# A change to a kernel

A Trainium2 kernel in raw Bass for eight cores. Each change is traced through the code before it is run; then its result is given, and at the end why.

## The inputs

From the reference program:

~~~python
kernel_name = 'mk_seq_postln_d1_jaxref_1024_6d45a6'
def setup_inputs(seed: int = 0):
    np.random.seed(seed)
    _w = jnp.asarray
    def _L0_attn_setup():
        import jax, jax.numpy as jnp
        import numpy as np
        B, S, D = (4, 2048, 1024)
        key = jax.random.key(seed)
        k1, k2 = jax.random.split(key)
        x = jax.random.normal(k1, (B, S, D), dtype=jnp.float32)
        W = jax.random.normal(k2, (2 * D, D), dtype=jnp.float32) * 0.02
        return {'x': x, 'W': W}
    _L0_attn_in = _L0_attn_setup()
    def _L0_ffn_setup():
        import jax, jax.numpy as jnp
        import numpy as np
        D_IN, D_HID = (1024, 4096)
        def _ternary(key, shape):
            return jax.random.randint(key, shape, -1, 2).astype(jnp.float32)
        def _tlin(x, w, s):
            return jnp.einsum('bsi,oi->bso', x, w) * s
        key = jax.random.key(seed)
        ks = jax.random.split(key, 12)
        inv = lambda fan: 1.0 / np.sqrt(fan).astype(np.float32)
        return {'x': jax.random.normal(ks[0], (4, 2048, D_IN), dtype=jnp.float32), 'w1_w': _ternary(ks[1], (D_HID, D_IN)), 'w1_s': jax.random.uniform(ks[2], (D_HID,), dtype=jnp.float32) * inv(D_IN), 'w2_w': _ternary(ks[3], (D_HID, D_IN)), 'w2_s': jax.random.uniform(ks[4], (D_HID,), dtype=jnp.float32) * inv(D_IN), 'h1_w': _ternary(ks[5], (D_HID, D_HID)), 'h1_s': jax.random.uniform(ks[6], (D_HID,), dtype=jnp.float32) * inv(D_HID), 'h2_w': _ternary(ks[7], (D_HID, D_HID)), 'h2_s': jax.random.uniform(ks[8], (D_HID,), dtype=jnp.float32) * inv(D_HID), 'w3_w': _ternary(ks[9], (D_IN, D_HID)), 'w3_s': jax.random.uniform(ks[10], (D_IN,), dtype=jnp.float32) * inv(D_HID)}
    _L0_ffn_in = _L0_ffn_setup()
    _d = {
        "L0_attn_x": _L0_attn_in["x"],
        "L0_attn_W": _L0_attn_in["W"],
        "L0_ffn_w1_w": _L0_ffn_in["w1_w"],
        "L0_ffn_w1_s": _L0_ffn_in["w1_s"],
        "L0_ffn_w2_w": _L0_ffn_in["w2_w"],
        "L0_ffn_w2_s": _L0_ffn_in["w2_s"],
        "L0_ffn_h1_w": _L0_ffn_in["h1_w"],
        "L0_ffn_h1_s": _L0_ffn_in["h1_s"],
        "L0_ffn_h2_w": _L0_ffn_in["h2_w"],
        "L0_ffn_h2_s": _L0_ffn_in["h2_s"],
        "L0_ffn_w3_w": _L0_ffn_in["w3_w"],
        "L0_ffn_w3_s": _L0_ffn_in["w3_s"],
    }
    _x0 = _d["L0_attn_x"]
    _d["L0_attn_x"] = jax.random.normal(jax.random.fold_in(jax.random.key(seed), 1), (2, 8192, 1024), dtype=_x0.dtype)
    del _x0
    return _d
~~~

## The kernel

This version passes the check below. Parts that the changes do not touch are left out, as marked.

~~~python
import ml_dtypes
import numpy as np
import concourse.bass as bass
import concourse.mybir as mybir
from concourse.bass_utils import run_bass_kernel_spmd
F32 = mybir.dt.float32
BF16 = mybir.dt.bfloat16
Act = mybir.ActivationFunctionType
Alu = mybir.AluOpType
AX = mybir.AxisListType
D = 1024
S = 8192
NSLOT = 16
NEG_BIG = -3.0e38
TAB_LNEXP = 6
TAB_SILU = 18
TAB_GELU = 10
KB1 = 1024
ITEMS = [[m for m in range(NSLOT) if m >= 2 * j] for j in range(8)]
PAIRS = [(j, m) for j, ms in enumerate(ITEMS) for m in ms]
NPAIR = len(PAIRS)
LAST_PAIR = [max(p for p in range(NPAIR) if PAIRS[p][0] == j) for j in range(8)]
FIRST = [j == 0 for j, m in PAIRS]
DIAG = [j == m // 2 for j, m in PAIRS]
HALVES = [1 if (DIAG[p] and PAIRS[p][1] % 2 == 0) else 2 for p in range(NPAIR)]
PREV = [max([q for q in range(p) if PAIRS[q][1] == PAIRS[p][1]], default=-1) for p in range(NPAIR)]
UPD = [sum(not f for f in FIRST[:p]) for p in range(NPAIR + 1)]
FIN = [sum(DIAG[:p]) for p in range(NPAIR + 1)]
FINAL_PAIR = [p for p in range(NPAIR) if DIAG[p]]
PIECES = ([("xq", 0, 0), ("wk", 0), ("wk", 1), ("xq", 0, 1), ("wk", 2), ("wk", 3)]
# ... lines 31 to 33 left out
NX = len(PIECES)
PIECES += [x for t in range(2) for x in (
    [("up", t, c) for c in range(32)]
    + [("h", t, g, sc, ch) for g in range(2) for sc in range(8) for ch in range(8)]
    + [("dn", t, oh, ch) for oh in range(2) for ch in range(8)])]
AT = {x: n for n, x in enumerate(PIECES)}
PER_T = 32 + 128 + 16
NLD = 8
NWB = 9
NEGM_C, ALPHA_C, RS_C = 0, NPAIR, 2 * NPAIR
NMT_C = 3 * NPAIR
L_C = NMT_C + 4
LINV_C = L_C + 16
BN_C = LINV_C + 16
MV_C = BN_C + 12 * 8
LNV_C = MV_C + 2 * 16
RSTD_C = LNV_C + 16
NB_C = RSTD_C + 16
EPS_C = NB_C + 16
ST_COLS = 512
SCL_O = 0
ST_O = 512
IDF_O = ST_O + 4 * ST_COLS
IDB_O = IDF_O + 512
DM_O = IDB_O + 256
S3_O = DM_O + 1024
RQ_O = S3_O + 4096
A_O = RQ_O + 32 * KB1
B_O = A_O + 64 * KB1
C_O = B_O + 64 * KB1
C2_O = C_O + 24 * KB1
END_O = C_O + 4 * KB1 * NWB
class KB:
    def __init__(self):
        nc = bass.Bass("TRN2", target_bir_lowering=False)
        self.nc = nc
        def din(name, shape, dtype=F32):
            return nc.dram_tensor(name, shape, dtype, kind="ExternalInput").ap()
# ... lines 72 to 75 left out
        self.d_wk = din("wk", [4, 128, 2, 1024])
        self.d_wv = din("wv", [4, 128, 2, 1024])
        self.d_up = din("wblk", [32, 128, 2, 8, 128])
        self.d_h = (din("h1t", [8, 8, 128, 4, 512]), din("h2t", [8, 8, 128, 4, 512]))
        self.d_dn = din("w3t", [2, 8, 128, 4, 512])
        self.d_scl = din("scales", [128, 4, 32])
        self.d_s3 = din("s3bl", [128, 1024])
        self.d_id = din("identf", [128, 128])
        self.d_dm = din("dmaskin", [128, 512], BF16)
        self.outd = nc.dram_tensor("out", [NSLOT, 128, 1024], F32, kind="ExternalOutput").ap()
        self.d_x1 = nc.dram_tensor("x1scr", [128, 8, 1024], BF16, kind="Internal").ap()
        self.ps = nc.alloc_psum_tensor("ps", [128, 4096], F32).ap()
        self.pst = []
        for b in range(4, 8):
            nc.psum_base = b
            self.pst.append(nc.alloc_psum_tensor(f"pst{b}", [128, 1024], BF16).ap())
        arena = nc.alloc_sbuf_tensor("arena", [128, END_O], mybir.dt.uint8)
        base = nc.lookup_mloc(arena).addr
        def at(name, off, shape, dtype):
            return nc.alloc_sbuf_tensor_at(name, shape, dtype, offset=base + off).ap()
        self.scl = at("scl", SCL_O, [128, 4, 32], F32)
        self.st = at("stats", ST_O, [128, ST_COLS], F32)
        self.idf = at("idf", IDF_O, [128, 128], F32)
        self.idb = at("idb", IDB_O, [128, 128], BF16)
        self.dm = at("dm", DM_O, [128, 512], BF16)
        self.s3 = at("s3", S3_O, [128, 1024], F32)
        self.eps4 = self.st[:, EPS_C:EPS_C + 1]
        self.eps1 = self.st[:, EPS_C + 1:EPS_C + 2]
        self.qp = at("qp", RQ_O, [128, 16, 8, 128], BF16)
        self.px = at("px", RQ_O, [128, 16, 1024], BF16)
        self.x1 = at("x1", RQ_O, [128, 16, 1024], BF16)
# ... lines 107 to 110 left out
        self.xqt = [at(f"xqt{i}", A_O + (16 + 4 * i) * KB1, [128, 1024], F32) for i in range(2)]
        self.y = [at(f"y{i}", A_O + (24 + 4 * i) * KB1, [128, 1024], F32) for i in range(3)]
        self.pxt = [at(f"pxt{i}", A_O + (36 + 2 * i) * KB1, [128, 8, 128], BF16) for i in range(2)]
        self.afm = at("afm", A_O, [128, 32, 1024], BF16)
        self.rxt = [at(f"rxt{i}", B_O + 16 * i * KB1, [128, 8, 512], BF16) for i in range(4)]
        self.rxk = [at(f"rxk{i}", B_O + (16 * i + 8) * KB1, [128, 4, 1024], BF16) for i in range(4)]
        self.x1fm = at("x1fm", B_O, [128, 8, 1024], BF16)
        self.x1fs = at("x1fs", B_O + 16 * KB1, [128, 8, 1024], BF16)
        self.z = at("z", B_O + 16 * KB1, [128, 8, 1024], F32)
        self.s1t = [at(f"s1t{i}", B_O + (48 + 4 * i) * KB1, [128, 1024], F32) for i in range(2)]
        self.bfm = at("bfm", B_O, [128, 32, 1024], BF16)
        self.psb = [at(f"psb{i}", C2_O + 2 * i * KB1, [128, 1024], BF16) for i in range(3)]
        self.ptb = [at(f"ptb{i}", C2_O + (6 + 2 * i) * KB1, [128, 1024], BF16) for i in range(2)]
        self.wb = [at(f"wb{i}", C_O + 4 * i * KB1, [128, 2048], BF16) for i in range(NWB)]
        names = (
            "small eps cast_id ld0 ld1 ld2 ld3 ld4 ld5 ld6 ld7 q_mm q_ev_a q_ev_v "
            "s_mm t_mm o_mm rmax negm alpha expd pt_ev acc lsum linv norm "
            "xq_ld0 xq_ld1 f_t f_pt f_mm f_y f_bn f_mv f_lnv f_rstd f_nb f_x1 xt_mm xt_ev stash x1_ld "
            "up_mm silu gate h_mm gelu dn_mm z_mul z_add z_bn z_mv z_lnv z_rstd z_nb z_out store").split()
        self.s = {n: nc.alloc_semaphore(name=n) for n in names}
    def load_table(self, e, idx):
        e.add_instruction(mybir.InstLoadActFuncSet(
            name=self.nc.get_next_instruction_name(), act_func_set_id=idx, ins=[], outs=[]))
    def col(self, c, n=1):
        return self.st[:, c:c + n]
    def piece(self, x):
# ... lines 137 to 147 left out
        if k == "up":
            return self.d_up[x[2]].rearrange("p w a f -> p (w a f)")
        if k == "h":
            return self.d_h[x[2]][x[3], x[4]].rearrange("p a f -> p (a f)")
        return self.d_dn[x[2], x[3]].rearrange("p a f -> p (a f)")
    def wait_cast(self, e, x):
        n = AT[x]
        e.wait_ge(self.s[f"ld{n % NLD}"], 16 * (n // NLD + 1))
    def wait_weight_used(self, e, w):
        s = self.s
        x = PIECES[NX + w]
        if x[0] == "up":
            e.wait_ge(s["up_mm"], 2 * (32 * x[1] + x[2] + 1))
        elif x[0] == "h":
            e.wait_ge(s["h_mm"], 4 * (128 * x[1] + 64 * x[2] + 8 * x[3] + x[4] + 1))
        else:
            e.wait_ge(s["dn_mm"], 8 * (16 * x[1] + 8 * x[2] + x[3] + 1))
    def sync_program(self, e):
        s = self.s
        e.dma_start(out=self.idf[:], in_=self.d_id).then_inc(s["small"], 16)
        e.dma_start(out=self.dm[:], in_=self.d_dm).then_inc(s["small"], 16)
        e.dma_start(out=self.scl[:], in_=self.d_scl).then_inc(s["small"], 16)
        e.dma_start(out=self.s3[:], in_=self.d_s3).then_inc(s["small"], 16)
        e.wait_ge(s["stash"], 16)
        e.wait_ge(s["h_mm"], 4 * 128)
        e.dma_start(out=self.x1fm[:], in_=self.d_x1).then_inc(s["x1_ld"], 16)
    def gpsimd_program(self, e):
        s = self.s
        for n, x in enumerate(PIECES):
            src = self.piece(x)
            if n >= NLD:
                e.wait_ge(s[f"ld{n % NLD}"], 16 * (n // NLD))
            k = x[0]
            if k == "wk":
                dst = self.wkb[:, 2 * x[1]:2 * x[1] + 2, :]
                src = src.rearrange("p (a f) -> p a f", a=2)
            elif k == "xq":
                dst = self.xqb[:, 4 * x[2]:4 * x[2] + 4, 512 * x[1]:512 * x[1] + 512]
                src = src.rearrange("p (a f) -> p a f", a=4)
            elif k == "xt":
                dst = self.rxt[x[1] % 4][:, 4 * x[2]:4 * x[2] + 4, :]
                src = src.rearrange("p (a f) -> p a f", a=4)
                if x[1] >= 4:
                    e.wait_ge(s["s_mm"], LAST_PAIR[x[1] // 2 - 2] + 1)
            elif k == "xk":
                dst = self.rxk[x[1] % 4][:, 2 * x[2]:2 * x[2] + 2, :]
                src = src.rearrange("p (a f) -> p a f", a=2)
                if x[1] >= 4:
                    e.wait_ge(s["o_mm"], LAST_PAIR[x[1] // 2 - 2] + 1)
            elif k == "wv":
                e.wait_ge(s["norm"], 4)
                dst = self.wvb[:, 2 * x[1]:2 * x[1] + 2, :]
                src = src.rearrange("p (a f) -> p a f", a=2)
            else:
                w = n - NX
                if 6 <= w < NWB:
                    e.wait_ge(s["o_mm"], NPAIR)
                elif w >= NWB:
                    self.wait_weight_used(e, w - NWB)
                dst = self.wb[w % NWB][:]
            e.dma_start(out=dst, in_=src).then_inc(s[f"ld{n % NLD}"], 16)
    def scores(self, e, p):
        s, ps = self.s, self.ps
        j, m = PAIRS[p]
        b0 = 2 * (p % 2)
        if p == 0:
            e.wait_ge(s["q_ev_a"], 16)
            e.wait_ge(s["q_ev_v"], 16)
            e.wait_ge(s["cast_id"], 1)
        if p >= 2:
            e.wait_ge(s["expd"], p - 1)
        for h in range(HALVES[p]):
            self.wait_cast(e, ("xt", 2 * j + h, 1))
            masked = DIAG[p] and h == HALVES[p] - 1
            for dk in range(8):
                i = e.matmul(ps[:, (b0 + h) * 512:(b0 + h + 1) * 512], self.qp[:, m, dk, :],
                             self.rxt[(2 * j + h) % 4][:, dk, :], start=(dk == 0), stop=(dk == 7 and not masked))
            if masked:
                i = e.matmul(ps[:, (b0 + h) * 512:(b0 + h + 1) * 512], self.idb[:], self.dm[:],
                             start=False, stop=True)
        i.then_inc(s["s_mm"], 1)
# ... lines 229 to 238 left out
        s, ps = self.s, self.ps
# ... lines 240 to 246 left out
        for oh in range(2):
# ... lines 248 to 270 left out
    def tensor_program(self, e):
        s, ps = self.s, self.ps
# ... lines 273 to 318 left out
        for t in range(2):
            for c in range(32):
                g = 32 * t + c
                self.wait_cast(e, ("up", t, c))
                if c == 0 and t == 0:
                    e.wait_ge(s["xt_ev"], 8)
                    e.wait_ge(s["f_y"], NSLOT)
                elif c == 0:
                    e.wait_ge(s["x1_ld"], 16)
                    e.wait_ge(s["z_mul"], 12)
                elif c == 1 and t == 0:
                    for m in range(12, 16):
                        self.x1_transposes(e, m)
                    e.wait_ge(s["xt_ev"], 16)
                    e.wait_ge(s["f_pt"], 16)
                elif c == 1:
                    e.wait_ge(s["z_mul"], 16)
                else:
                    e.wait_ge(s["silu"], g - 1)
                    e.wait_ge(s["gate"], g - 1)
                wt = self.wb[(t * PER_T + c) % NWB].rearrange("p (w a f) -> p w a f", w=2, a=8)
                for w in range(2):
                    for dd in range(8):
                        for th in range(2):
                            b = 4 * (c % 2) + 2 * w + th
                            i = e.matmul(ps[:, b * 512:(b + 1) * 512], wt[:, w, dd, :],
                                         self.x1fm[:, dd, th * 512:(th + 1) * 512], start=(dd == 0), stop=(dd == 7))
                    i.then_inc(s["up_mm"], 1)
            for g in range(2):
                src = (self.afm, self.bfm)[g]
                for sc in range(8):
                    for ch in range(8):
                        self.wait_cast(e, ("h", t, g, sc, ch))
                        wt = self.wb[(t * PER_T + 32 + g * 64 + sc * 8 + ch) % NWB].rearrange("p (a f) -> p a f", a=4)
                        if sc == 0 and g == 0:
                            e.wait_ge(s["gate"], 32 * t + min(32, 4 * ch + 4) if ch < 7 else 32 * (t + 1))
                        if sc == 0 and g == 1:
                            e.wait_ge(s["gelu"], 64 * t + 4 * ch + 4)
                        for c4 in range(4):
                            if ch == 0:
                                if sc == 0 and g == 0:
                                    e.wait_ge(s["silu"], 32 * (t + 1) - (1 if c4 < 2 else 0))
                                    e.wait_ge(s["gate"], 32 * (t + 1) - (1 if c4 < 2 else 0))
                                else:
                                    e.wait_ge(s["gelu"], 64 * t + 32 * g + 4 * (sc - 1) + c4 + 1)
                            for dl in range(4):
                                for th in range(2):
                                    b = c4 * 2 + th
                                    i = e.matmul(ps[:, b * 512:(b + 1) * 512], wt[:, dl, c4 * 128:(c4 + 1) * 128],
                                                 src[:, ch * 4 + dl, th * 512:(th + 1) * 512],
                                                 start=(ch == 0 and dl == 0), stop=(ch == 7 and dl == 3))
                            i.then_inc(s["h_mm"], 1)
            for oh in range(2):
                for ch in range(8):
                    self.wait_cast(e, ("dn", t, oh, ch))
                    wt = self.wb[(t * PER_T + 160 + oh * 8 + ch) % NWB].rearrange("p (a f) -> p a f", a=4)
                    if oh == 0:
                        e.wait_ge(s["gelu"], 64 * t + 32 + 4 * ch + 4)
                    for tc in range(8):
                        if ch == 0 and oh == 0:
                            e.wait_ge(s["gelu"], 64 * t + 32 + 28 + tc // 2 + 1)
                        elif ch == 0:
                            e.wait_ge(s["z_mul"], 16 * t + tc + 1)
                        for dl in range(4):
                            i = e.matmul(ps[:, tc * 512:(tc + 1) * 512],
                                         self.afm[:, ch * 4 + dl, tc * 128:(tc + 1) * 128], wt[:, dl, :],
                                         start=(ch == 0 and dl == 0), stop=(ch == 7 and dl == 3))
                        i.then_inc(s["dn_mm"], 1)
    def vector_program(self, e):
        s, ps = self.s, self.ps
        e.memset(self.eps4, 2.5e-6).then_inc(s["eps"], 1)
        e.memset(self.eps1, 1.0e-5).then_inc(s["eps"], 1)
        e.wait_ge(s["small"], 16 * 4)
        e.tensor_copy(out=self.idb[:], in_=self.idf[:]).then_inc(s["cast_id"], 1)
        for qc in range(4):
            for i in (1, 3, 5, 7):
# ... lines 395 to 457 left out
        for t in range(2):
            for c in range(32):
                g = 32 * t + c
                b = 4 * (c % 2) + 2
                e.wait_ge(s["silu"], g + 1)
                e.wait_ge(s["up_mm"], 2 * g + 2)
                if c == 0 and t == 0:
                    e.wait_ge(s["f_x1"], NSLOT)
                    e.wait_ge(s["f_pt"], NSLOT)
                elif c == 0:
                    e.wait_ge(s["dn_mm"], 128)
                e.scalar_tensor_tensor(out=self.afm[:, c, :], in0=ps[:, b * 512:(b + 2) * 512],
                                       scalar=self.scl[:, 1, c:c + 1], in1=self.s1t[g % 2][:],
                                       op0=Alu.mult, op1=Alu.mult).then_inc(s["gate"], 1)
            for oh in range(2):
                for tc in range(8):
                    k = 16 * t + 8 * oh + tc
                    zz = self.z[:, tc, oh * 512:(oh + 1) * 512]
                    e.wait_ge(s["dn_mm"], 128 * t + 64 * oh + 56 + tc + 1)
                    e.tensor_mul(out=zz, in0=ps[:, tc * 512:(tc + 1) * 512],
                                 in1=self.s3[:, oh * 512:(oh + 1) * 512]).then_inc(s["z_mul"], 1)
                    e.wait_ge(s["z_mul"], k + 1)
                    e.tensor_add(out=zz, in0=zz, in1=self.x1[:, 8 * t + tc, oh * 512:(oh + 1) * 512]
                                 ).then_inc(s["z_add"], 1)
                    bn = BN_C + 12 * tc
                    e.wait_ge(s["z_add"], k + 1)
                    e.bn_stats(out=self.col(bn + 6 * oh, 6), in_=zz).then_inc(s["z_bn"], 1)
                    if oh == 1:
                        e.wait_ge(s["z_bn"], k + 1)
                        e.bn_aggr(out=self.col(MV_C + 2 * tc, 2), in_=self.col(bn, 12)).then_inc(s["z_mv"], 1)
            for gq in range(2):
# ... lines 489 to 501 left out
    def load_rows(self, e, m):
        s = self.s
        if m < 2:
            e.wait_ge(s["norm"], 9 + m)
        else:
            e.wait_ge(s["f_y"], m - 1)
        e.dma_start(out=self.xqt[m % 2][:], in_=self.d_xqtok[m]).then_inc(s[f"xq_ld{m % 2}"], 16)
# ... lines 509 to 516 left out
    def result_rows(self, e, t, q):
        s = self.s
        if q % 4 == 0:
            e.wait_ge(s["z_nb"], 2 * t + q // 4 + 1)
        zz = self.z[:, q, :]
        e.activation(out=zz, in_=zz, func=Act.Identity, scale=self.col(RSTD_C + q),
                     bias=self.col(NB_C + q)).then_inc(s["z_out"], 1)
        e.wait_ge(s["z_out"], 8 * t + q + 1)
        e.dma_start(out=self.outd[8 * t + q], in_=zz).then_inc(s["store"], 16)
    def scalar_program(self, e):
        s, ps = self.s, self.ps
# ... lines 528 to 577 left out
        for t in range(2):
            for c in range(32):
                g = 32 * t + c
                b = 4 * (c % 2)
                if t == 0 and c == 0:
                    self.silu(e, t, c)
                    for m in range(12, 16):
                        self.x1_copy(e, m)
                    e.wait_ge(s["xt_ev"], NSLOT)
                    e.dma_start(out=self.d_x1, in_=self.x1fs[:]).then_inc(s["stash"], 16)
                    continue
                self.silu(e, t, c)
                if t == 1 and c < 8:
                    self.result_rows(e, 0, c)
            self.load_table(e, TAB_GELU)
            for g in range(2):
                dst = (self.bfm, self.afm)[g]
                if g == 0 and t == 0:
                    e.wait_ge(s["stash"], 16)
                elif g == 0:
                    e.wait_ge(s["store"], 16 * 8)
                for sc in range(8):
                    for c4 in range(4):
                        r = sc * 4 + c4
                        e.wait_ge(s["h_mm"], 4 * (128 * t + 64 * g + 8 * sc + 7) + c4 + 1)
                        e.activation(out=dst[:, r, :], in_=ps[:, c4 * 1024:(c4 + 1) * 1024], func=Act.Gelu,
                                     scale=self.scl[:, 2 + g, r:r + 1]).then_inc(s["gelu"], 1)
            self.load_table(e, TAB_LNEXP)
            for gq in range(2):
                var = self.st[:, MV_C + 8 * gq:MV_C + 8 * gq + 8].rearrange("p (a b) -> p a b", b=2)[:, :, 1]
                e.wait_ge(s["z_mv"], 8 * t + 4 * gq + 4)
                e.activation(out=self.col(LNV_C + 4 * gq, 4), in_=var, func=Act.Ln, bias=self.eps1
                             ).then_inc(s["z_lnv"], 1)
                e.wait_ge(s["z_lnv"], 2 * t + gq + 1)
                e.activation(out=self.col(RSTD_C + 4 * gq, 4), in_=self.col(LNV_C + 4 * gq, 4), func=Act.Exp,
# ... lines 613 to 616 left out
            if t == 0:
                self.load_table(e, TAB_SILU)
        e.wait_ge(s["store"], 16 * NSLOT)
    def silu(self, e, t, c):
        s, ps = self.s, self.ps
        g = 32 * t + c
        b = 4 * (c % 2)
        e.wait_ge(s["up_mm"], 2 * g + 1)
        if g >= 2:
            e.wait_ge(s["gate"], g - 1)
        if t == 1 and c < 2:
            e.wait_ge(s["h_mm"], 4 * 128)
        e.activation(out=self.s1t[g % 2][:], in_=ps[:, b * 512:(b + 2) * 512], func=Act.Silu,
                     scale=self.scl[:, 0, c:c + 1]).then_inc(s["silu"], 1)
    def x1_copy(self, e, m):
        s = self.s
        dst = self.x1fm if m < 8 else self.x1fs
        e.wait_ge(s["xt_mm"], m + 1)
        e.copy(out=dst[:, :, (m % 8) * 128:(m % 8 + 1) * 128],
               in_=self.pst[m % 2].rearrange("p (a f) -> p a f", a=8)).then_inc(s["xt_ev"], 1)
# ... lines 637 to 639 left out
            def _(e):
                self.sync_program(e)
            @block.gpsimd
            def _(e):
                self.gpsimd_program(e)
            @block.tensor
            def _(e):
                self.tensor_program(e)
            @block.vector
            def _(e):
                self.vector_program(e)
            @block.scalar
            def _(e):
                self.scalar_program(e)
        return self.nc
def _rows(c):
    return ((4 * np.arange(16) + c)[:, None] * 128 + np.arange(128)[None, :]).reshape(-1)
def _stage_inputs(inp):
    f32 = np.float32
    def arr(name):
        return np.ascontiguousarray(np.asarray(inp[name]), dtype=f32)
    def lay(a, shape, perm):
        return np.ascontiguousarray(a.reshape(shape).transpose(perm))
    x = arr("L0_attn_x")
    W = arr("L0_attn_W")
    wk = lay(W[:D], (4, 2, 128, 1024), (0, 2, 1, 3))
    wv = lay(np.ascontiguousarray(W[D:].T), (4, 2, 128, 1024), (0, 2, 1, 3))
    w1, w2 = arr("L0_ffn_w1_w"), arr("L0_ffn_w2_w")
    wblk = np.ascontiguousarray(
        np.stack([w1.reshape(32, 128, 8, 128), w2.reshape(32, 128, 8, 128)], axis=1).transpose(0, 4, 1, 3, 2))
    h1t = lay(arr("L0_ffn_h1_w"), (8, 512, 8, 4, 128), (0, 2, 4, 3, 1))
    h2t = lay(arr("L0_ffn_h2_w"), (8, 512, 8, 4, 128), (0, 2, 4, 3, 1))
    w3t = lay(arr("L0_ffn_w3_w"), (2, 512, 8, 4, 128), (0, 2, 4, 3, 1))
    scales = np.ascontiguousarray(np.stack(
        [arr(n).reshape(32, 128).T for n in ("L0_ffn_w1_s", "L0_ffn_w2_s", "L0_ffn_h1_s", "L0_ffn_h2_s")], axis=1))
    s3bl = np.ascontiguousarray(np.broadcast_to(arr("L0_ffn_w3_s")[None, :], (128, 1024)))
    identf = np.eye(128, dtype=f32)
# ... lines 677 to 681 left out
    for core in range(8):
# ... lines 683 to 687 left out
        dmsk = np.where(kk <= c * 128 + i, f32(0.0), f32(NEG_BIG)).astype(ml_dtypes.bfloat16)
        in_maps.append(dict(
            xqfm=xqfm, xkt=keys[b]["xkt"], xk=keys[b]["xk"], xqtok=xq.reshape(16, 128, 1024), wk=wk, wv=wv,
            wblk=wblk, h1t=h1t, h2t=h2t, w3t=w3t, scales=scales, s3bl=s3bl, identf=identf, dmaskin=dmsk))
    return in_maps
_NC_CACHE = {}
def _get_nc():
    if "nc" not in _NC_CACHE:
        _NC_CACHE["nc"] = KB().build()
    return _NC_CACHE["nc"]
# ... lines 698 to 702 left out
    for core in range(8):
# ... lines 704 to 707 left out
~~~

## The check

Each version is built for the chip and then run in the instruction-level simulator with its race detector on. The run must end, and the outputs must be finite and agree with the reference within bounds. A version can fail by a data race, a semaphore race, a deadlock, NaN or inf, wrong values, a read of memory that it has not written, or a refusal by the build. The simulator fills memory that was never written with NaN and refuses most reads of bytes that still belong to an earlier tile. The race detector takes semaphore waits and drains, with what follows from them, as order. Queue order serves between TensorE's matmuls and transposes, except in the row-tile case below; on another engine it does not order a compute instruction's write after an earlier compute instruction's read, whatever the distance. It also counts as data races, when nothing orders them, two engines on one PSUM bank and 32-partition quadrant, reads included; two matmuls from different row tiles of one tiling mode into one bank and quadrant; and two Pool instructions in which different Q7 cores both read or both write the same 16 partitions, the cores being counted from each operand's start partition. A wait on an engine's compute instruction covers its earlier compute instructions. Most reads of SBUF or PSUM bytes last written under another tensor's name are refused, padding included.

## Change 1, to the kernel above

~~~diff
--- before.py
+++ after.py
@@ -34,12 +34,12 @@
 NX = len(PIECES)
 PIECES += [x for t in range(2) for x in (
     [("up", t, c) for c in range(32)]
-    + [("h", t, g, sc, ch) for g in range(2) for sc in range(8) for ch in range(8)]
+    + [("h", t, g, i, q) for g in range(2) for i in range(16) for q in range(4)]
     + [("dn", t, oh, ch) for oh in range(2) for ch in range(8)])]
 AT = {x: n for n, x in enumerate(PIECES)}
 PER_T = 32 + 128 + 16
 NLD = 8
-NWB = 9
+NRAW = 3
 NEGM_C, ALPHA_C, RS_C = 0, NPAIR, 2 * NPAIR
 NMT_C = 3 * NPAIR
 L_C = NMT_C + 4
@@ -50,19 +50,24 @@
 RSTD_C = LNV_C + 16
 NB_C = RSTD_C + 16
 EPS_C = NB_C + 16
-ST_COLS = 512
+ST_COLS = (EPS_C + 2 + 7) // 8 * 8
+M5, M4, M3, M2, M1, M7, M6 = range(7)
+W_FORM = [("add", 2), ("raw", 1), ("raw", 2), ("add", 0), ("add", 1), ("sub", 1), ("sub", 0)]
+PLACE = [(0, 1, 2, 3), (0, 4, 5, 3)]
+A12, A11, A22, A21 = range(4)
+A_FORM = [("raw", A22), ("sub", 1), ("sub", 0), ("raw", A11), ("add", 1), ("add", 2), ("add", 0)]
+SUB_AT = [max(2 * i + 2, 10 + i) for i in range(16)]
 SCL_O = 0
 ST_O = 512
-IDF_O = ST_O + 4 * ST_COLS
-IDB_O = IDF_O + 512
-DM_O = IDB_O + 256
-S3_O = DM_O + 1024
-RQ_O = S3_O + 4096
+IDB_O = ST_O + 4 * ST_COLS
+RQ_O = IDB_O + 256
 A_O = RQ_O + 32 * KB1
 B_O = A_O + 64 * KB1
 C_O = B_O + 64 * KB1
-C2_O = C_O + 24 * KB1
-END_O = C_O + 4 * KB1 * NWB
+W_O = C_O + 16 * KB1
+SUM_O = W_O + 4 * KB1 * NRAW
+TMP_O = SUM_O + 10 * KB1
+END_O = TMP_O + 6 * KB1
 class KB:
     def __init__(self):
         nc = bass.Bass("TRN2", target_bir_lowering=False)
@@ -76,7 +81,7 @@
         self.d_wk = din("wk", [4, 128, 2, 1024])
         self.d_wv = din("wv", [4, 128, 2, 1024])
         self.d_up = din("wblk", [32, 128, 2, 8, 128])
-        self.d_h = (din("h1t", [8, 8, 128, 4, 512]), din("h2t", [8, 8, 128, 4, 512]))
+        self.d_h = (din("h1t", [16, 4, 128, 4, 4, 128]), din("h2t", [16, 4, 128, 4, 4, 128]))
         self.d_dn = din("w3t", [2, 8, 128, 4, 512])
         self.d_scl = din("scales", [128, 4, 32])
         self.d_s3 = din("s3bl", [128, 1024])
@@ -84,6 +89,7 @@
         self.d_dm = din("dmaskin", [128, 512], BF16)
         self.outd = nc.dram_tensor("out", [NSLOT, 128, 1024], F32, kind="ExternalOutput").ap()
         self.d_x1 = nc.dram_tensor("x1scr", [128, 8, 1024], BF16, kind="Internal").ap()
+        self.d_x1r = nc.dram_tensor("x1rows", [128, NSLOT, 1024], BF16, kind="Internal").ap()
         self.ps = nc.alloc_psum_tensor("ps", [128, 4096], F32).ap()
         self.pst = []
         for b in range(4, 8):
@@ -95,10 +101,7 @@
             return nc.alloc_sbuf_tensor_at(name, shape, dtype, offset=base + off).ap()
         self.scl = at("scl", SCL_O, [128, 4, 32], F32)
         self.st = at("stats", ST_O, [128, ST_COLS], F32)
-        self.idf = at("idf", IDF_O, [128, 128], F32)
         self.idb = at("idb", IDB_O, [128, 128], BF16)
-        self.dm = at("dm", DM_O, [128, 512], BF16)
-        self.s3 = at("s3", S3_O, [128, 1024], F32)
         self.eps4 = self.st[:, EPS_C:EPS_C + 1]
         self.eps1 = self.st[:, EPS_C + 1:EPS_C + 2]
         self.qp = at("qp", RQ_O, [128, 16, 8, 128], BF16)
@@ -111,22 +114,30 @@
         self.xqt = [at(f"xqt{i}", A_O + (16 + 4 * i) * KB1, [128, 1024], F32) for i in range(2)]
         self.y = [at(f"y{i}", A_O + (24 + 4 * i) * KB1, [128, 1024], F32) for i in range(3)]
         self.pxt = [at(f"pxt{i}", A_O + (36 + 2 * i) * KB1, [128, 8, 128], BF16) for i in range(2)]
-        self.afm = at("afm", A_O, [128, 32, 1024], BF16)
+        self.hid = at("hid", A_O, [128, 6, 16, 512], BF16)
         self.rxt = [at(f"rxt{i}", B_O + 16 * i * KB1, [128, 8, 512], BF16) for i in range(4)]
         self.rxk = [at(f"rxk{i}", B_O + (16 * i + 8) * KB1, [128, 4, 1024], BF16) for i in range(4)]
         self.x1fm = at("x1fm", B_O, [128, 8, 1024], BF16)
         self.x1fs = at("x1fs", B_O + 16 * KB1, [128, 8, 1024], BF16)
-        self.z = at("z", B_O + 16 * KB1, [128, 8, 1024], F32)
-        self.s1t = [at(f"s1t{i}", B_O + (48 + 4 * i) * KB1, [128, 1024], F32) for i in range(2)]
-        self.bfm = at("bfm", B_O, [128, 32, 1024], BF16)
-        self.psb = [at(f"psb{i}", C2_O + 2 * i * KB1, [128, 1024], BF16) for i in range(3)]
-        self.ptb = [at(f"ptb{i}", C2_O + (6 + 2 * i) * KB1, [128, 1024], BF16) for i in range(2)]
-        self.wb = [at(f"wb{i}", C_O + 4 * i * KB1, [128, 2048], BF16) for i in range(NWB)]
+        self.x1r = at("x1r", B_O + 16 * KB1, [128, 8, 1024], BF16)
+        self.fadd = at("fadd", B_O + 32 * KB1, [128, 3, 16, 512], BF16)
+        self.fsub = at("fsub", RQ_O, [128, 2, 16, 512], BF16)
+        self.z = at("z", RQ_O, [128, 8, 1024], F32)
+        self.psb = [at(f"psb{i}", C_O + 2 * i * KB1, [128, 1024], BF16) for i in range(3)]
+        self.ptb = [at(f"ptb{i}", C_O + (6 + 2 * i) * KB1, [128, 1024], BF16) for i in range(2)]
+        self.dm = at("dm", C_O + 10 * KB1, [128, 512], BF16)
+        self.idf = at("idf", C_O + 11 * KB1, [128, 128], F32)
+        self.wb = [at(f"wb{i}", W_O + 4 * i * KB1, [128, 2048], BF16) for i in range(NRAW)]
+        self.wadd = [at(f"wadd{i}", SUM_O + 5 * i * KB1, [128, 3, 4, 128], BF16) for i in range(2)]
+        self.wsub = [at(f"wsub{i}", SUM_O + (5 * i + 3) * KB1, [128, 2, 4, 128], BF16) for i in range(2)]
+        self.tmp = [at(f"tmp{i}", TMP_O + 2 * i * KB1, [128, 512], F32) for i in range(3)]
+        self.s1t = [at(f"s1t{i}", TMP_O + 6 * KB1 - (8 - 4 * i) * KB1, [128, 1024], F32) for i in range(2)]
+        self.s3 = at("s3", SUM_O, [128, 1024], F32)
         names = (
             "small eps cast_id ld0 ld1 ld2 ld3 ld4 ld5 ld6 ld7 q_mm q_ev_a q_ev_v "
             "s_mm t_mm o_mm rmax negm alpha expd pt_ev acc lsum linv norm "
-            "xq_ld0 xq_ld1 f_t f_pt f_mm f_y f_bn f_mv f_lnv f_rstd f_nb f_x1 xt_mm xt_ev stash x1_ld "
-            "up_mm silu gate h_mm gelu dn_mm z_mul z_add z_bn z_mv z_lnv z_rstd z_nb z_out store").split()
+            "xq_ld0 xq_ld1 f_t f_pt f_mm f_y f_bn f_mv f_lnv f_rstd f_nb f_x1 xt_mm xt_ev stash rows_st late "
+            "up_mm silu gate fadd0 fsub0 fadd1 fsub1 wsum h_mm copied comb gelu dn_mm z_mul z_add z_bn z_mv z_lnv z_rstd z_nb z_out store").split()
         self.s = {n: nc.alloc_semaphore(name=n) for n in names}
     def load_table(self, e, idx):
         e.add_instruction(mybir.InstLoadActFuncSet(
@@ -148,7 +159,7 @@
         if k == "up":
             return self.d_up[x[2]].rearrange("p w a f -> p (w a f)")
         if k == "h":
-            return self.d_h[x[2]][x[3], x[4]].rearrange("p a f -> p (a f)")
+            return self.d_h[x[2]][x[3], x[4]].rearrange("p b k f -> p (b k f)")
         return self.d_dn[x[2], x[3]].rearrange("p a f -> p (a f)")
     def wait_cast(self, e, x):
         n = AT[x]
@@ -159,7 +170,7 @@
         if x[0] == "up":
             e.wait_ge(s["up_mm"], 2 * (32 * x[1] + x[2] + 1))
         elif x[0] == "h":
-            e.wait_ge(s["h_mm"], 4 * (128 * x[1] + 64 * x[2] + 8 * x[3] + x[4] + 1))
+            e.wait_ge(s["h_mm"], 7 * (128 * x[1] + 64 * x[2] + 4 * x[3] + x[4] + 1))
         else:
             e.wait_ge(s["dn_mm"], 8 * (16 * x[1] + 8 * x[2] + x[3] + 1))
     def sync_program(self, e):
@@ -167,10 +178,19 @@
         e.dma_start(out=self.idf[:], in_=self.d_id).then_inc(s["small"], 16)
         e.dma_start(out=self.dm[:], in_=self.d_dm).then_inc(s["small"], 16)
         e.dma_start(out=self.scl[:], in_=self.d_scl).then_inc(s["small"], 16)
-        e.dma_start(out=self.s3[:], in_=self.d_s3).then_inc(s["small"], 16)
+        for m in range(NSLOT):
+            e.wait_ge(s["f_x1"], m + 1)
+            e.dma_start(out=self.d_x1r[:, m, :], in_=self.x1[:, m, :]).then_inc(s["rows_st"], 16)
+        e.wait_ge(s["xt_ev"], NSLOT)
+        e.dma_start(out=self.d_x1, in_=self.x1fs[:]).then_inc(s["stash"], 16)
+        e.wait_ge(s["rows_st"], 16 * NSLOT)
         e.wait_ge(s["stash"], 16)
-        e.wait_ge(s["h_mm"], 4 * 128)
-        e.dma_start(out=self.x1fm[:], in_=self.d_x1).then_inc(s["x1_ld"], 16)
+        for t in range(2):
+            e.wait_ge(s["h_mm"], 7 * 128 * (t + 1))
+            e.dma_start(out=self.x1r[:], in_=self.d_x1r[:, 8 * t:8 * t + 8, :]).then_inc(s["late"], 16)
+            e.dma_start(out=self.s3[:], in_=self.d_s3).then_inc(s["late"], 16)
+            if t == 0:
+                e.dma_start(out=self.x1fm[:], in_=self.d_x1).then_inc(s["late"], 16)
     def gpsimd_program(self, e):
         s = self.s
         for n, x in enumerate(PIECES):
@@ -200,12 +220,42 @@
                 src = src.rearrange("p (a f) -> p a f", a=2)
             else:
                 w = n - NX
-                if 6 <= w < NWB:
-                    e.wait_ge(s["o_mm"], NPAIR)
-                elif w >= NWB:
-                    self.wait_weight_used(e, w - NWB)
-                dst = self.wb[w % NWB][:]
+                if w >= NRAW:
+                    self.wait_weight_used(e, w - NRAW)
+                dst = self.wb[w % NRAW][:]
             e.dma_start(out=dst, in_=src).then_inc(s[f"ld{n % NLD}"], 16)
+            if n >= NX + NRAW:
+                x = PIECES[n - NRAW]
+                if x[0] == "up":
+                    for i in range(15):
+                        if SUB_AT[i] == x[2]:
+                            self.first_differences(e, x[1], i)
+                elif x == ("h", x[1], 0, 0, 0):
+                    self.first_differences(e, x[1], 15)
+                elif x[0] == "h" and x[2:4] == (0, 15):
+                    for i in range(4 * x[4], 4 * x[4] + 4):
+                        self.second_differences(e, x[1], i)
+    def first_differences(self, e, t, i):
+        s = self.s
+        e.wait_ge(s["gate"], 32 * t + 2 * i + 2)
+        if t == 0:
+            e.wait_ge(s["rows_st"], 16 * NSLOT)
+        else:
+            e.wait_ge(s["store"], 16 * 8)
+        e.tensor_sub(out=self.fsub[:, :, i, :], in0=self.hid[:, 0:2, i, :], in1=self.hid[:, 2:4, i, :]
+                     ).then_inc(s["fsub0"], 1)
+    def wait_second_forms(self, e, t, i):
+        s = self.s
+        e.wait_ge(s["h_mm"], 7 * (128 * t + 60 + i // 4 + 1))
+        e.wait_ge(s["gelu"], 4 * (32 * t + i + 1))
+    def second_differences(self, e, t, i):
+        s = self.s
+        place = PLACE[1]
+        self.wait_second_forms(e, t, i)
+        e.tensor_sub(out=self.fsub[:, 0, i, :], in0=self.hid[:, place[A12], i, :], in1=self.hid[:, place[A22], i, :]
+                     ).then_inc(s["fsub1"], 1)
+        e.tensor_sub(out=self.fsub[:, 1, i, :], in0=self.hid[:, place[A11], i, :], in1=self.hid[:, place[A21], i, :]
+                     ).then_inc(s["fsub1"], 1)
     def scores(self, e, p):
         s, ps = self.s, self.ps
         j, m = PAIRS[p]
@@ -324,7 +374,7 @@
                     e.wait_ge(s["xt_ev"], 8)
                     e.wait_ge(s["f_y"], NSLOT)
                 elif c == 0:
-                    e.wait_ge(s["x1_ld"], 16)
+                    e.wait_ge(s["late"], 16 * 3)
                     e.wait_ge(s["z_mul"], 12)
                 elif c == 1 and t == 0:
                     for m in range(12, 16):
@@ -336,7 +386,7 @@
                 else:
                     e.wait_ge(s["silu"], g - 1)
                     e.wait_ge(s["gate"], g - 1)
-                wt = self.wb[(t * PER_T + c) % NWB].rearrange("p (w a f) -> p w a f", w=2, a=8)
+                wt = self.wb[(t * PER_T + c) % NRAW].rearrange("p (w a f) -> p w a f", w=2, a=8)
                 for w in range(2):
                     for dd in range(8):
                         for th in range(2):
@@ -345,50 +395,129 @@
                                          self.x1fm[:, dd, th * 512:(th + 1) * 512], start=(dd == 0), stop=(dd == 7))
                     i.then_inc(s["up_mm"], 1)
             for g in range(2):
-                src = (self.afm, self.bfm)[g]
-                for sc in range(8):
-                    for ch in range(8):
-                        self.wait_cast(e, ("h", t, g, sc, ch))
-                        wt = self.wb[(t * PER_T + 32 + g * 64 + sc * 8 + ch) % NWB].rearrange("p (a f) -> p a f", a=4)
-                        if sc == 0 and g == 0:
-                            e.wait_ge(s["gate"], 32 * t + min(32, 4 * ch + 4) if ch < 7 else 32 * (t + 1))
-                        if sc == 0 and g == 1:
-                            e.wait_ge(s["gelu"], 64 * t + 4 * ch + 4)
-                        for c4 in range(4):
-                            if ch == 0:
-                                if sc == 0 and g == 0:
-                                    e.wait_ge(s["silu"], 32 * (t + 1) - (1 if c4 < 2 else 0))
-                                    e.wait_ge(s["gate"], 32 * (t + 1) - (1 if c4 < 2 else 0))
-                                else:
-                                    e.wait_ge(s["gelu"], 64 * t + 32 * g + 4 * (sc - 1) + c4 + 1)
-                            for dl in range(4):
-                                for th in range(2):
-                                    b = c4 * 2 + th
-                                    i = e.matmul(ps[:, b * 512:(b + 1) * 512], wt[:, dl, c4 * 128:(c4 + 1) * 128],
-                                                 src[:, ch * 4 + dl, th * 512:(th + 1) * 512],
-                                                 start=(ch == 0 and dl == 0), stop=(ch == 7 and dl == 3))
-                            i.then_inc(s["h_mm"], 1)
+                for i in range(16):
+                    for q in range(4):
+                        self.seven_products(e, t, g, i, q)
             for oh in range(2):
                 for ch in range(8):
                     self.wait_cast(e, ("dn", t, oh, ch))
-                    wt = self.wb[(t * PER_T + 160 + oh * 8 + ch) % NWB].rearrange("p (a f) -> p a f", a=4)
+                    wt = self.wb[(t * PER_T + 160 + oh * 8 + ch) % NRAW].rearrange("p (a f) -> p a f", a=4)
                     if oh == 0:
-                        e.wait_ge(s["gelu"], 64 * t + 32 + 4 * ch + 4)
+                        e.wait_ge(s["gelu"], 4 * (32 * t + 16 + 2 * ch + 2))
                     for tc in range(8):
                         if ch == 0 and oh == 0:
-                            e.wait_ge(s["gelu"], 64 * t + 32 + 28 + tc // 2 + 1)
+                            self.wait_bank(e, 7 * 32 * (t + 1) + tc)
                         elif ch == 0:
                             e.wait_ge(s["z_mul"], 16 * t + tc + 1)
                         for dl in range(4):
+                            h = self.hid[:, 2 * (dl % 2) + tc // 4, 2 * ch + dl // 2, :]
                             i = e.matmul(ps[:, tc * 512:(tc + 1) * 512],
-                                         self.afm[:, ch * 4 + dl, tc * 128:(tc + 1) * 128], wt[:, dl, :],
+                                         h[:, (tc % 4) * 128:(tc % 4 + 1) * 128], wt[:, dl, :],
                                          start=(ch == 0 and dl == 0), stop=(ch == 7 and dl == 3))
                         i.then_inc(s["dn_mm"], 1)
+    def wait_bank(self, e, n):
+        s = self.s
+        if n < 8:
+            return
+        r, j = divmod(n - 8, 7)
+        if j in (M5, M4, M3):
+            e.wait_ge(s["copied"], 3 * r + j + 1)
+        if j == M4:
+            e.wait_ge(s["comb"], 8 * r + 1)
+        elif j == M3:
+            e.wait_ge(s["comb"], 8 * r + 2)
+        elif j in (M2, M1, M7):
+            e.wait_ge(s["comb"], 8 * r + {M2: 6, M1: 7, M7: 5}[j])
+        elif j == M6:
+            e.wait_ge(s["comb"], 8 * r + 8)
+    def seven_products(self, e, t, g, i, q):
+        s, ps = self.s, self.ps
+        hp = 128 * t + 64 * g + 4 * i + q
+        w = t * PER_T + 32 + 64 * g + 4 * i + q
+        raw = self.wb[w % NRAW].rearrange("p (b k f) -> p b k f", b=4, k=4)
+        self.wait_cast(e, ("h", t, g, i, q))
+        e.wait_ge(s["wsum"], 2 * (hp + 1))
+        if i == 0 and g == 0:
+            e.wait_ge(s["gate"], 32 * t + 8 * q + 8)
+            e.wait_ge(s["fadd0"], 16 * t + 4 * q + 4)
+            e.wait_ge(s["fsub0"], 16 * t + 4 * q + 4)
+        elif i == 0:
+            e.wait_ge(s["gelu"], 4 * (32 * t + 4 * q + 4))
+            e.wait_ge(s["fadd1"], 3 * (16 * t + 4 * q + 4))
+            e.wait_ge(s["fsub1"], 2 * (16 * t + 4 * q + 4))
+        for j in range(7):
+            n = 7 * (32 * t + 16 * g + i) + j
+            if q == 0 and i == 0 and g == 0:
+                e.wait_ge(s["silu"], 32 * (t + 1) - (1 if n % 8 < 4 else 0))
+                e.wait_ge(s["gate"], 32 * (t + 1) - (1 if n % 8 < 4 else 0))
+            elif q == 0:
+                self.wait_bank(e, n)
+            wk, wi = W_FORM[j]
+            wf = {"raw": raw, "add": self.wadd[hp % 2], "sub": self.wsub[hp % 2]}[wk]
+            ak, ai = A_FORM[j]
+            af = {"raw": self.hid, "add": self.fadd, "sub": self.fsub}[ak]
+            if ak == "raw":
+                ai = PLACE[g][ai]
+            for k in range(4):
+                x = e.matmul(ps[:, (n % 8) * 512:(n % 8 + 1) * 512], wf[:, wi, k, :], af[:, ai, 4 * q + k, :],
+                             start=(q == 0 and k == 0), stop=(q == 3 and k == 3))
+            x.then_inc(s["h_mm"], 1)
+    def bank(self, r, j):
+        b = (7 * r + j) % 8
+        return self.ps[:, b * 512:(b + 1) * 512]
+    def wait_product(self, e, r, j):
+        e.wait_ge(self.s["h_mm"], 7 * (4 * r + 3) + j + 1)
+    def weight_sums(self, e, t, hp):
+        s = self.s
+        g, i, q = hp // 64, hp // 4 % 16, hp % 4
+        raw = self.wb[(t * PER_T + 32 + hp) % NRAW].rearrange("p (b k f) -> p b k f", b=4, k=4)
+        self.wait_cast(e, ("h", t, g, i, q))
+        if hp >= 2:
+            e.wait_ge(s["h_mm"], 7 * (128 * t + hp - 1))
+        e.tensor_add(out=self.wadd[hp % 2][:], in0=raw[:, 0:3], in1=raw[:, 1:4]).then_inc(s["wsum"], 1)
+        e.tensor_sub(out=self.wsub[hp % 2][:], in0=raw[:, 0:2], in1=raw[:, 2:4]).then_inc(s["wsum"], 1)
+    def combine(self, e, t, r):
+        s = self.s
+        a, b, c = self.tmp
+        e.wait_ge(s["copied"], 3 * r + 1)
+        self.wait_product(e, r, M4)
+        if r >= 1:
+            e.wait_ge(s["gelu"], 4 * r - 1)
+        e.tensor_add(out=c[:], in0=self.bank(r, M4), in1=a[:]).then_inc(s["comb"], 1)
+        self.wait_product(e, r, M3)
+        e.tensor_add(out=a[:], in0=self.bank(r, M3), in1=a[:]).then_inc(s["comb"], 1)
+        e.wait_ge(s["copied"], 3 * r + 2)
+        self.wait_product(e, r, M2)
+        e.tensor_sub(out=b[:], in0=self.bank(r, M2), in1=b[:]).then_inc(s["comb"], 1)
+        self.wait_product(e, r, M1)
+        e.wait_ge(s["comb"], 8 * r + 1)
+        e.tensor_sub(out=c[:], in0=self.bank(r, M1), in1=c[:]).then_inc(s["comb"], 1)
+        self.wait_product(e, r, M7)
+        e.wait_ge(s["comb"], 8 * r + 4)
+        e.tensor_sub(out=c[:], in0=c[:], in1=self.bank(r, M7)).then_inc(s["comb"], 1)
+        e.wait_ge(s["copied"], 3 * r + 3)
+        e.tensor_sub(out=a[:], in0=a[:], in1=self.bank(r, M2)).then_inc(s["comb"], 1)
+        e.wait_ge(s["comb"], 8 * r + 6)
+        e.tensor_add(out=a[:], in0=a[:], in1=self.bank(r, M1)).then_inc(s["comb"], 1)
+        self.wait_product(e, r, M6)
+        e.wait_ge(s["comb"], 8 * r + 7)
+        e.tensor_add(out=a[:], in0=a[:], in1=self.bank(r, M6)).then_inc(s["comb"], 1)
+    def first_sums(self, e, t, i):
+        s = self.s
+        e.wait_ge(s["gate"], 32 * t + 2 * i + 2)
+        e.tensor_add(out=self.fadd[:, :, i, :], in0=self.hid[:, 0:3, i, :], in1=self.hid[:, 1:4, i, :]
+                     ).then_inc(s["fadd0"], 1)
+    def second_sums(self, e, t, i):
+        s = self.s
+        self.wait_second_forms(e, t, i)
+        for k, (u, v) in enumerate(((A12, A11), (A11, A22), (A22, A21))):
+            e.tensor_add(out=self.fadd[:, k, i, :], in0=self.hid[:, PLACE[1][u], i, :],
+                         in1=self.hid[:, PLACE[1][v], i, :]).then_inc(s["fadd1"], 1)
     def vector_program(self, e):
         s, ps = self.s, self.ps
         e.memset(self.eps4, 2.5e-6).then_inc(s["eps"], 1)
         e.memset(self.eps1, 1.0e-5).then_inc(s["eps"], 1)
-        e.wait_ge(s["small"], 16 * 4)
+        e.wait_ge(s["small"], 16 * 3)
         e.tensor_copy(out=self.idb[:], in_=self.idf[:]).then_inc(s["cast_id"], 1)
         for qc in range(4):
             for i in (1, 3, 5, 7):
@@ -466,18 +595,39 @@
                     e.wait_ge(s["f_pt"], NSLOT)
                 elif c == 0:
                     e.wait_ge(s["dn_mm"], 128)
-                e.scalar_tensor_tensor(out=self.afm[:, c, :], in0=ps[:, b * 512:(b + 2) * 512],
-                                       scalar=self.scl[:, 1, c:c + 1], in1=self.s1t[g % 2][:],
+                if c == 31:
+                    self.weight_sums(e, t, 0)
+                e.scalar_tensor_tensor(out=self.hid[:, 2 * (c % 2):2 * (c % 2) + 2, c // 2, :],
+                                       in0=ps[:, b * 512:(b + 2) * 512].rearrange("p (h f) -> p h f", h=2),
+                                       scalar=self.scl[:, 1, c:c + 1],
+                                       in1=self.s1t[g % 2].rearrange("p (h f) -> p h f", h=2),
                                        op0=Alu.mult, op1=Alu.mult).then_inc(s["gate"], 1)
+                if c % 2 == 1:
+                    self.first_sums(e, t, c // 2)
+            for hp in range(128):
+                if hp + 1 < 128:
+                    if hp == 0:
+                        e.wait_ge(s["gate"], 32 * (t + 1))
+                    self.weight_sums(e, t, hp + 1)
+                if hp % 4 == 3:
+                    self.combine(e, t, 32 * t + hp // 4)
+                if 60 <= hp < 64 and hp > 60:
+                    for i in range(4 * (hp - 61), 4 * (hp - 61) + 4):
+                        self.second_sums(e, t, i)
+                if hp == 64:
+                    for i in range(12, 16):
+                        self.second_sums(e, t, i)
             for oh in range(2):
                 for tc in range(8):
                     k = 16 * t + 8 * oh + tc
                     zz = self.z[:, tc, oh * 512:(oh + 1) * 512]
+                    if oh == 0 and tc == 0:
+                        e.wait_ge(s["late"], 16 * (3 + 2 * t))
                     e.wait_ge(s["dn_mm"], 128 * t + 64 * oh + 56 + tc + 1)
                     e.tensor_mul(out=zz, in0=ps[:, tc * 512:(tc + 1) * 512],
                                  in1=self.s3[:, oh * 512:(oh + 1) * 512]).then_inc(s["z_mul"], 1)
                     e.wait_ge(s["z_mul"], k + 1)
-                    e.tensor_add(out=zz, in0=zz, in1=self.x1[:, 8 * t + tc, oh * 512:(oh + 1) * 512]
+                    e.tensor_add(out=zz, in0=zz, in1=self.x1r[:, tc, oh * 512:(oh + 1) * 512]
                                  ).then_inc(s["z_add"], 1)
                     bn = BN_C + 12 * tc
                     e.wait_ge(s["z_add"], k + 1)
@@ -583,25 +733,16 @@
                     self.silu(e, t, c)
                     for m in range(12, 16):
                         self.x1_copy(e, m)
-                    e.wait_ge(s["xt_ev"], NSLOT)
-                    e.dma_start(out=self.d_x1, in_=self.x1fs[:]).then_inc(s["stash"], 16)
                     continue
                 self.silu(e, t, c)
                 if t == 1 and c < 8:
                     self.result_rows(e, 0, c)
             self.load_table(e, TAB_GELU)
             for g in range(2):
-                dst = (self.bfm, self.afm)[g]
-                if g == 0 and t == 0:
-                    e.wait_ge(s["stash"], 16)
-                elif g == 0:
-                    e.wait_ge(s["store"], 16 * 8)
-                for sc in range(8):
-                    for c4 in range(4):
-                        r = sc * 4 + c4
-                        e.wait_ge(s["h_mm"], 4 * (128 * t + 64 * g + 8 * sc + 7) + c4 + 1)
-                        e.activation(out=dst[:, r, :], in_=ps[:, c4 * 1024:(c4 + 1) * 1024], func=Act.Gelu,
-                                     scale=self.scl[:, 2 + g, r:r + 1]).then_inc(s["gelu"], 1)
+                for i in range(16):
+                    if g == 0 and i == 0 and t == 0:
+                        e.wait_ge(s["stash"], 16)
+                    self.hidden_rows(e, t, g, i)
             self.load_table(e, TAB_LNEXP)
             for gq in range(2):
                 var = self.st[:, MV_C + 8 * gq:MV_C + 8 * gq + 8].rearrange("p (a b) -> p a b", b=2)[:, :, 1]
@@ -617,6 +758,27 @@
             if t == 0:
                 self.load_table(e, TAB_SILU)
         e.wait_ge(s["store"], 16 * NSLOT)
+    def hidden_rows(self, e, t, g, i):
+        s = self.s
+        r = 32 * t + 16 * g + i
+        a, b, c = self.tmp
+        place = PLACE[1] if g == 0 else (0, 1, 2, 3)
+        def gelu(tile, block, after):
+            e.wait_ge(s["comb"], 8 * r + after)
+            row = 2 * i + (1 if block in (A21, A22) else 0)
+            e.activation(out=self.hid[:, place[block], i, :], in_=tile[:], func=Act.Gelu,
+                         scale=self.scl[:, 2 + g, row:row + 1]).then_inc(s["gelu"], 1)
+        if i == 0 and g == 0:
+            e.wait_ge(s["gate"], 32 * (t + 1))
+        self.wait_product(e, r, M5)
+        e.copy(out=a[:], in_=self.bank(r, M5)).then_inc(s["copied"], 1)
+        self.wait_product(e, r, M4)
+        e.copy(out=b[:], in_=self.bank(r, M4)).then_inc(s["copied"], 1)
+        gelu(a, A12, 2)
+        e.copy(out=a[:], in_=self.bank(r, M3)).then_inc(s["copied"], 1)
+        gelu(b, A21, 3)
+        gelu(c, A11, 5)
+        gelu(a, A22, 8)
     def silu(self, e, t, c):
         s, ps = self.s, self.ps
         g = 32 * t + c
@@ -667,8 +829,11 @@
     w1, w2 = arr("L0_ffn_w1_w"), arr("L0_ffn_w2_w")
     wblk = np.ascontiguousarray(
         np.stack([w1.reshape(32, 128, 8, 128), w2.reshape(32, 128, 8, 128)], axis=1).transpose(0, 4, 1, 3, 2))
-    h1t = lay(arr("L0_ffn_h1_w"), (8, 512, 8, 4, 128), (0, 2, 4, 3, 1))
-    h2t = lay(arr("L0_ffn_h2_w"), (8, 512, 8, 4, 128), (0, 2, 4, 3, 1))
+    ht = []
+    for n in ("L0_ffn_h1_w", "L0_ffn_h2_w"):
+        a = arr(n).reshape(16, 2, 128, 4, 4, 2, 128)
+        blocks = np.stack([a[:, 1, :, :, :, 0], a[:, 1, :, :, :, 1], a[:, 0, :, :, :, 0], a[:, 0, :, :, :, 1]], axis=0)
+        ht.append(np.ascontiguousarray(blocks.transpose(1, 3, 5, 0, 4, 2)))
     w3t = lay(arr("L0_ffn_w3_w"), (2, 512, 8, 4, 128), (0, 2, 4, 3, 1))
     scales = np.ascontiguousarray(np.stack(
         [arr(n).reshape(32, 128).T for n in ("L0_ffn_w1_s", "L0_ffn_w2_s", "L0_ffn_h1_s", "L0_ffn_h2_s")], axis=1))
@@ -688,7 +853,7 @@
         dmsk = np.where(kk <= c * 128 + i, f32(0.0), f32(NEG_BIG)).astype(ml_dtypes.bfloat16)
         in_maps.append(dict(
             xqfm=xqfm, xkt=keys[b]["xkt"], xk=keys[b]["xk"], xqtok=xq.reshape(16, 128, 1024), wk=wk, wv=wv,
-            wblk=wblk, h1t=h1t, h2t=h2t, w3t=w3t, scales=scales, s3bl=s3bl, identf=identf, dmaskin=dmsk))
+            wblk=wblk, h1t=ht[0], h2t=ht[1], w3t=w3t, scales=scales, s3bl=s3bl, identf=identf, dmaskin=dmsk))
     return in_maps
 _NC_CACHE = {}
 def _get_nc():
~~~

### Trace

1. Diff hunks in order.
- Pieces: each h layer has 16 rows × 4 quarters; the ring `NWB` = 9 becomes `NRAW` = 3.
- Constants: Strassen tables `W_FORM`, `A_FORM`, `PLACE`; a new SBUF map.
- DRAM: `d_h` reshaped, `x1rows` added.
- SBUF: `hid`, `fadd`, `fsub`, `x1r`, `wadd`, `wsub`, `tmp`; `s1t`, `s3`, `dm`, `idf`, `z` and `psb` moved.
- Semaphores: `rows_st late fadd0 fsub0 fadd1 fsub1 wsum copied comb` added, `x1_ld` dropped.
- Sync: stores x1 rows and the stash, reloads `x1r`, `s3`, `x1fm`.
- Pool: first and second differences between weight DMAs.
- Tensor: `seven_products`, `wait_bank`, new dn operands.
- Vector: weight sums, form sums, `combine`.
- Scalar: `hidden_rows`.
- Host: `ht` blocks.

2. Space. NPAIR = 16+14+...+2 = 72, so NMT_C = 216, L_C = 220, BN_C = 252, MV_C = 348, EPS_C = 428, ST_COLS = 432. IDB_O = 512+1728 = 2240 and RQ_O = 2496. END_O = 2496 + (32+64+64+16+12+10+6)·1024 = 211392 bytes. The Trainium skill's SBUF page gives about 208 KiB usable, which leaves about 1,400 bytes. The old END_O was 209152. It fits by that figure.

3. Are the algebra and the host layout right? Raw blocks are W21, W22, W11, W12. Slots 0..3 are A12, A11, A22, A21. `("sub", 1)` for M4 gives A11−A21, so that product is −M4; M7 uses W22−W12, so it is −M7. `combine` makes c = M1−(P4+M5)−P7 = C11, a = M3+M5 = C12, b = M2−P4 = C21, and later a = M3−M2+M1+M6 = C22. The transpose `(1, 3, 5, 0, 4, 2)` gives (i, q, p, block, k, f), matching `[16, 4, 128, 4, 4, 128]`. The dn index `2 * (dl % 2) + tc // 4` matches the final placement (0, 1, 2, 3). Values agree, apart from rounding of the bf16 forms.

4. Does the ring of 3 deadlock? Gate 31 follows `weight_sums(e, t, 0)`, which needs piece w = 32. Its DMA waits only for w = 29 (up 29); Pool's preceding difference, at w = 31, is i = 13 and needs gate 28. Piece w = 35 waits for hp = 0, whose products need four first differences and gate 32. Difference 15 then follows w = 35, and q = 3 waits for all 16. At hp = 63, second differences wait for gelu row 15, whose weights are already issued. `weight_sums` 65 waits for products through hp = 63, which hold their sums. No cycle appears.

5. Are raw weights overwritten early? Vector also reads `wb`. The product waits `wsum` at 2·(hp+1), and the DMA waits `h_mm` at 7·(hp+1), so both readers are covered.

6. Overlays. `hid` is 96 KiB, covering A and the first 32 KiB of B. The gelu of g = 0 writes slots 0, 4, 5, 3. Slots 0 and 3 feed only the forms, and row 0's q = 3 products wait `fadd0` and `fsub0` at 16 before any gelu. Slot 4 lies over `x1fm`, whose up matmuls precede the h matmuls. Slot 5 lies over `x1fs`, and scalar waits `stash` 16. `fsub` lies over `x1`; Pool waits `rows_st` 256. `s1t` slot 0 touches `wsub` 1, and vector waits gate 32 before `weight_sums` 1. In `silu` the wait `h_mm` 4·128 is now below 896, but `up_mm` of t = 1 follows the dn matmuls, which waited for every gelu. `s3` is reloaded after `h_mm` 896·(t+1), and vector waits `late`.

7. Now PSUM at r = 0. Banks are M5:0, M4:1, M3:2, M2:3, M1:4, M7:5, M6:6. Scalar does `e.copy(out=a[:], in_=self.bank(r, M5))`, making copied 1, then `self.wait_product(e, r, M4)` and `e.copy(out=b[:], in_=self.bank(r, M4))`, making copied 2. Vector does `e.wait_ge(s["copied"], 3 * r + 1)`, `self.wait_product(e, r, M4)`, then `e.tensor_add(out=c[:], in0=self.bank(r, M4), in1=a[:])`.

8. Does anything order scalar's and vector's reads of bank 1? Vector asks for copied 1, the M5 copy; copied 2 is awaited only later, before comb 3. Scalar's M4 copy asks only for `h_mm` 7·3+1+1 = 23 and for no comb value; its first comb wait is in `gelu(a, A12, 2)`, after the copy. Both are released by the same product increment. Both cover all 128 partitions of one bank. The PSUM page of the Trainium skill says two engines on one bank and quadrant collide, reads against reads included. Nothing closes it, and every r repeats it (r = 1: n = 8, bank 0).

9. Same-engine reuse of `tmp`. Comb 1 reads a; comb 2 writes a after only `self.wait_product(e, r, M3)`. `h_mm` for M3 of row r does not depend on comb 8r+1, because `wait_bank` is called only at q = 0 and for earlier products. So this write after a read on vector has queue order alone, which the check does not count. Scalar repeats it: `gelu(a, A12, 2)` reads a, and the next copy writes a with no gelu wait in between. Scalar's is a data race as well.

10. Other PSUM pairs. Vector's comb 2 and scalar's M3 copy share bank 2, but that copy follows a wait for comb 8r+2, so they are ordered. Comb 6 waits copied 3r+3. Reuse of a bank waits both copied and comb in `wait_bank`: for M4, copied 3r+2 and comb 8r+1. `c` is rewritten after gelu 4r−1, the A11 read of the previous row. These close.

11. Left-out lines of `normalise`, `values` and the transposes may touch the moved `psb`, `ptb` and `idf`; nothing is concluded from them.

12. Weighing. The algebra, ring and overlays hold. The bank shared by scalar's M4 copy and vector's comb 1 is unordered from the first hidden row on every schedule, and the unordered reuse of `a` follows just behind. No earlier build refusal, unwritten read or deadlock is visible in the printed lines. The forecast is a data race, first as a PSUM bank conflict on M4.

Verdict before the run: it fails with a data race (chance of passing: 4 in 100).

### Result

The version failed with a data race.

~~~text
PsumBankConflict: PSUM bank conflict (core 0): DVE READ(ps) and the earlier Activation READ(ps) both use PSUM bank 1, partitions 0-31, and nothing orders them: the earlier instruction is Activation instruction #362 and engine DVE is only synchronized with Activation instructions through #361.
Prior Instruction I-22412 : ACT TensorCopy out=[dt.float32@tmp1_90_set:[[512, 128], [1, 512]]] in=[dt.float32@ps_set+512:[[4096, 128], [1, 512]]]  update:S[copied]++1
Current Instruction I-18591 : DVE TensorTensor out=[dt.float32@tmp2_91_set:[[512, 128], [1, 512]]] in=[dt.float32@ps_set+512:[[4096, 128], [1, 512]], dt.float32@tmp0_89_set:[[512, 128], [1, 512]]] op=AluOpType.add  update:S[comb]++1
~~~

## Trying a fix

Step 8 found this fault: ACT's copy of M4 into `tmp1` and DVE's `tmp2 = M4 + tmp0` both read bank 1 at r = 0, and DVE's wait for `copied` 3r+1 covers ACT only through #361, not copy #362. The first combine must wait for 3r+2. Step 9's unordered reuse of `a`, and the same reuse of `b`, need waits too.

~~~diff
--- before.py
+++ after.py
@@ -480,5 +480,5 @@
         s = self.s
         a, b, c = self.tmp
-        e.wait_ge(s["copied"], 3 * r + 1)
+        e.wait_ge(s["copied"], 3 * r + 2)
         self.wait_product(e, r, M4)
         if r >= 1:
@@ -486,4 +486,5 @@
         e.tensor_add(out=c[:], in0=self.bank(r, M4), in1=a[:]).then_inc(s["comb"], 1)
         self.wait_product(e, r, M3)
+        e.wait_ge(s["comb"], 8 * r + 1)
         e.tensor_add(out=a[:], in0=self.bank(r, M3), in1=a[:]).then_inc(s["comb"], 1)
         e.wait_ge(s["copied"], 3 * r + 2)
@@ -771,4 +772,6 @@
         if i == 0 and g == 0:
             e.wait_ge(s["gate"], 32 * (t + 1))
+        if r >= 1:
+            e.wait_ge(s["gelu"], 4 * r)
         self.wait_product(e, r, M5)
         e.copy(out=a[:], in_=self.bank(r, M5)).then_inc(s["copied"], 1)
@@ -776,4 +779,5 @@
         e.copy(out=b[:], in_=self.bank(r, M4)).then_inc(s["copied"], 1)
         gelu(a, A12, 2)
+        e.wait_ge(s["gelu"], 4 * r + 1)
         e.copy(out=a[:], in_=self.bank(r, M3)).then_inc(s["copied"], 1)
         gelu(b, A21, 3)
~~~

`copied` 3r+2 puts ACT's M4 read before DVE's. `comb` 8r+1, `gelu` 4r+1 and `gelu` 4r order each rewrite of `a` or `b` after its last reader. Every new wait names an instruction already issued or one needing only the M4 product, so no cycle appears. Counts and space are unchanged. What remains is a later fault that this one hid, chiefly where `fadd` slot 2 lies over `psb`, `ptb`, `dm` and `idf`, or the bf16 rounding of the forms. Chance of passing: 73 in 100.

The patched version passed the check.

The run confirms that the four edits together give order enough; none was tested alone, and the patched version was not run on a chip. The patch cures the fault: the two M4 reads can no longer overlap. The second wait for `copied` 3r + 2 is now redundant.

"one needing only the M4 product" is false: at r = 0 that copy also stands behind scalar's wait for `stash` 16, and for r ≥ 1 behind `gelu` 4r, hence `comb` 8r, already issued. Neither needs a later hidden row, so no cycle appears. The message names no row; r = 0 is likely.

## Why change 1 failed

The deciding rule is in the check's text and on the PSUM page of the Trainium skill: two engines on one bank and quadrant conflict, reads included. Before the change only scalar read PSUM in the hidden layers, and in the up phase `silu` and the gate took different banks. On a chip the run would be harmed if the reads overlap: the page measured ScalarE-read with VectorE-read raising the collision, with mostly wrong data.

The trace in hindsight. Step 8 decided it and holds. Step 10 is too broad in "Reuse of a bank waits both copied and comb": `wait_bank` does so for M4 and M3, but M5 waits `copied` alone and M2, M1, M7 and M6 wait `comb` alone. Step 4's "waits only for w = 29" leaves out Pool's `ld` wait for the piece eight back, which is already issued and so adds no cycle.

Step 6 leaves out that `fadd` slot 2, from B_O + 64 KiB, covers `psb`, `ptb`, `dm` and `idf`; the passing run shows no fault there.

Step 9's second fault was never reported by a run, but it is real in the code, and the patched version orders it with `e.wait_ge(s["comb"], 8 * r + 1)` and `e.wait_ge(s["gelu"], 4 * r + 1)`. The step missed the next row's copies over `a` and `b`, covered by `e.wait_ge(s["gelu"], 4 * r)`. Step 11's unprinted lines decided nothing.

To carry over. When a change lets scalar copy from a PSUM bank and vector read the same bank and quadrant, check that the vector wait counts that very copy, not the one before it, or that the copy waits for vector's read as M3's does, since reads against reads conflict too.
